# A change to a kernel

A Trainium2 kernel in Tile for eight cores. Each change is traced through the code before it is run; then its result is given, and at the end why.

## The inputs

From the reference program:

~~~python
kernel_name = 'mk_hybrid_d1_jaxref_r8_3efc69'
~~~

The reference program's inputs, by name, type and shape, before any split over the cores:

~~~text
L0_attn_a_x: bfloat16 [16, 256, 128]
L0_attn_a_Wq: bfloat16 [128, 128]
L0_attn_a_bq: bfloat16 [128]
L0_attn_a_Wk: bfloat16 [128, 128]
L0_attn_a_bk: bfloat16 [128]
L0_attn_a_Wv: bfloat16 [128, 128]
L0_attn_a_bv: bfloat16 [128]
L0_attn_a_Wo: bfloat16 [128, 128]
L0_attn_a_bo: bfloat16 [128]
L0_attn_a_nrope_freq: bfloat16 [1]
L0_attn_b_attn_w: bfloat16 [384, 128]
L0_attn_b_attn_b: bfloat16 [384]
L0_attn_b_out_w: bfloat16 [128, 128]
L0_attn_b_out_b: bfloat16 [128]
L0_ffn_w1_w: bfloat16 [512, 128]
L0_ffn_w1_s: bfloat16 [512]
L0_ffn_w2_w: bfloat16 [512, 128]
L0_ffn_w2_s: bfloat16 [512]
L0_ffn_h1_w: bfloat16 [512, 512]
L0_ffn_h1_s: bfloat16 [512]
L0_ffn_h2_w: bfloat16 [512, 512]
L0_ffn_h2_s: bfloat16 [512]
L0_ffn_w3_w: bfloat16 [128, 512]
L0_ffn_w3_s: bfloat16 [128]
~~~

## The kernel

This version passes the check below.

~~~python
import contextlib
import math
import numpy as np
import concourse.bass as bass
import concourse.tile as tile
from concourse import mybir
F32 = mybir.dt.float32
BF = mybir.dt.bfloat16
ACTF = mybir.ActivationFunctionType
ALU = mybir.AluOpType
PI = math.pi
EPS = 1e-5
BASE_FREQ = 10000.0
MIN_L = 1.0 - 17 / 100.0
SDT_L = (BASE_FREQ - MIN_L * BASE_FREQ) * 2.0
ROPE_SCALE = 2.0 * PI / 255.0
SET_EXP = "natural_log_exp_and_others"
SET_SILU = "silu_and_others"
SET_GELU = "gelu_and_others"
SET_EXP2 = "exp_and_others"
def input_shard_spec():
    c = ("core_a", "core_b", "hbm")
    spec = {"L0_attn_a_x": (c, None, None), "L0_attn_b_attn_w": (c, None), "L0_attn_b_out_w": (c, None)}
    c4 = ("core_a", "core_b")
    spec |= {"L0_ffn_h1_w": (c4, "hbm"), "L0_ffn_h2_w": (c4, "hbm"), "L0_ffn_w3_w": (None, c4)}
    spec |= {"L0_ffn_w1_w": (c4, None), "L0_ffn_w2_w": (c4, None)}
    for n in ("w1", "w2", "h1", "h2"):
        spec[f"L0_ffn_{n}_s"] = (c4,)
    return spec
def _consts():
    p = np.arange(128)
    d = p % 64
    spatial = d >= 32
    j = (d - 32) % 16
    c = np.zeros((128, 6), np.float32)
    c[:, 0] = np.where(spatial, -j / 16.0, 0.0)
    c[:, 1] = np.where(spatial, ROPE_SCALE, 0.0)
    for i in range(4):
        c[:, 2 + i] = p % 32 // 8 == i
    return c
def kernel(tc: tile.TileContext, ins: dict, outs: list) -> None:
    nc = tc.nc
    out = outs[0][:, :, :]
    PE, ACT, DVE, POOL = nc.tensor, nc.scalar, nc.vector, nc.gpsimd
    g = lambda n: ins["L0_" + n][tuple(slice(None) for _ in ins["L0_" + n].shape)]
    with contextlib.ExitStack() as es:
        cp = es.enter_context(tc.sbuf_pool(name="cp", bufs=1))
        wk = es.enter_context(tc.sbuf_pool(name="wk", bufs=2))
        pS = es.enter_context(tc.psum_pool(name="pS", bufs=4))
        pF = es.enter_context(tc.psum_pool(name="pF", bufs=3))
        pM = es.enter_context(tc.psum_pool(name="pM", bufs=1))
        def S_t(shape, dt=F32):
            return pS.tile(shape, dt, tag="S", name="psS")
        def F_t(shape, dt=F32):
            return pF.tile(shape, dt, tag="F", name="psF")
        Mb = pM.tile([128, 2, 256], F32, tag="M", name="psM")
        mc = [0]
        def M_t(shape, dt=F32):
            mc[0] += 1
            t = Mb[:, mc[0] % 2]
            if dt != F32:
                t = t.bitcast(dt)
            n = math.prod(shape[1:])
            t = t[0 : shape[0], 0:n]
            return t if len(shape) == 2 else t.rearrange("p (a b) -> p a b", b=shape[-1])
        last_act = [None]
        def chain(bi):
            if last_act[0] is not None:
                tc.add_manual_dep(
                    bi.ins, last_act[0],
                    mybir.DependencyInfo(mybir.DependencyClass.NoSync, mybir.DependencyReason.DATA),
                    reason="activation table order",
                )
            last_act[0] = bi.ins.name
            return bi
        act = lambda *a, **k: chain(ACT.activation(*a, **k))
        table = lambda n: chain(ACT.preload_act_table_set(n))
        table(SET_SILU)
        ident = cp.tile([128, 128], BF, name="ident")
        m01 = cp.tile([128, 128], BF, name="m01")
        ones = cp.tile([128, 512], BF, name="ones")
        bpi = cp.tile([128, 2], F32, name="bpi")
        eps = cp.tile([128, 1], F32, name="eps")
        nhalf = cp.tile([128, 2], F32, name="nhalf")
        wrot = cp.tile([128, 2, 128], BF, name="wrot")
        zb = cp.tile([128, 4, 128], BF, name="zb")
        zo = cp.tile([128, 2, 128], BF, name="zo")
        tio = cp.tile([128, 2, 128], F32, name="tio")
        DVE.memset(ones[:, 0:128], 1.0)
        DVE.memset(ones[:, 128:512], 1.0)
        DVE.memset(zb[:], 0.0)
        POOL.affine_select(ident[:], ones[:, 0:128], pattern=[[1, 128]], compare_op=ALU.is_equal, fill=0.0, base=0, channel_multiplier=-1)
        DVE.memset(bpi[:, 0:1], -PI / 2)
        DVE.memset(bpi[:, 1:2], -PI / 4)
        DVE.memset(eps[:], EPS)
        DVE.memset(nhalf[:], -0.5)
        DVE.memset(wrot[:], 0.0)
        DVE.memset(zo[:], 0.0)
        POOL.iota(tio[:], pattern=[[1, 2], [2, 128]], base=0, channel_multiplier=0, allow_small_or_imprecise_dtypes=True)
        warm = F_t([128, 512])
        for _ in range(8):
            PE.matmul(warm[:], ones[:, 0:128], ones[:], start=True, stop=True)
        frq = cp.tile([128, 1], BF, name="frq")
        cst = cp.tile([128, 6], F32, name="cst")
        ctab = nc.inline_tensor(_consts(), name="ctab")
        xin = cp.tile([128, 2, 2, 128], BF, name="xin")
        wa = cp.tile([128, 4, 128], BF, name="wa")
        rows = cp.tile([1, 8, 128], BF, name="rows")
        rw = cp.tile([128, 7, 128], BF, name="rw")
        rb = cp.tile([64, 128], BF, name="rb")
        sc16 = cp.tile([128, 5], BF, name="sc16")
        wdma = lambda i, n: nc.sync.dma_start(out=wa[:, i], in_=g("attn_a_" + n)[:, :])
        rdma = lambda dst, n, eng=POOL: eng.dma_start(out=dst, in_=g(n)[:].unsqueeze(0))
        sdma = lambda c, n, eng: eng.dma_start(out=sc16[:, c : c + 1], in_=g(f"ffn_{n}_s")[:].unsqueeze(1))
        xv = g("attn_a_x").rearrange("b (p j) e -> b p j e", j=2)
        nc.sync.dma_start(out=frq[:], in_=g("attn_a_nrope_freq")[:].partition_broadcast(128))
        nc.sync.dma_start(out=xin[:, 0], in_=xv[0])
        nc.sync.dma_start(out=cst[:], in_=ctab[:, :])
        nc.sync.dma_start(out=xin[:, 1], in_=xv[1])
        rdma(zb[0:1, 0], "attn_a_bq")
        rdma(zb[0:1, 1], "attn_a_bk")
        nc.sync.dma_start(out=rw[:, 0], in_=g("ffn_w1_w")[:, :])
        sdma(0, "w1", nc.sync)
        wdma(0, "Wq")
        wdma(1, "Wk")
        rdma(rows[0:1, 2], "attn_a_bv", nc.sync)
        rdma(rows[0:1, 3], "attn_a_bo", nc.sync)
        nc.sync.dma_start(out=rw[:, 1], in_=g("ffn_w2_w")[:, :])
        sdma(1, "w2", nc.sync)
        nc.sync.dma_start(out=rw[:, 2:4], in_=g("ffn_h1_w").rearrange("p (k i) -> p k i", k=2))
        sdma(2, "h1", nc.sync)
        wdma(2, "Wv")
        nc.sync.dma_start(out=rw[:, 4:6], in_=g("ffn_h2_w").rearrange("p (k i) -> p k i", k=2))
        sdma(3, "h2", nc.sync)
        nc.sync.dma_start(out=rw[:, 6], in_=g("ffn_w3_w")[:, :])
        sdma(4, "w3", nc.sync)
        nc.sync.dma_start(out=rb[0:48], in_=g("attn_b_attn_w")[:, :])
        nc.sync.dma_start(out=rb[48:64], in_=g("attn_b_out_w")[:, :])
        wdma(3, "Wo")
        def late_loads():
            ab = g("attn_b_attn_b").rearrange("(o h c d) -> o c h d", o=1, c=3, d=8)
            for c in range(3):
                nc.sync.dma_start(out=rows[:, 5 + c].rearrange("o (h d) -> o h d", d=8), in_=ab[:, c])
            rdma(rows[0:1, 4], "attn_b_out_b", nc.sync)
        class Norm:
            def __init__(self, X):
                self.X = X
                self.mv = wk.tile([128, 2, 2], F32, name="mv")
                self.rs = wk.tile([128, 2], F32, name="rs")
            def st(self):
                self.t = wk.tile([128, 2, 6], F32, name="st")
                for j in range(2):
                    DVE.bn_stats(self.t[:, j], self.X[:, j])
            def rstd(self, on_act=False):
                mv, rs = self.mv, self.rs
                for j in range(2):
                    DVE.bn_aggr(mv[:, j], self.t[:, j])
                if on_act:
                    act(rs[:], mv[:, :, 1], ACTF.Ln, bias=eps[:])
                    act(rs[:], rs[:], ACTF.Exp, scale=-0.5)
                else:
                    DVE.tensor_scalar(rs[:], mv[:, :, 1], EPS, None, op0=ALU.add)
                    POOL.tensor_tensor(rs[:], rs[:], nhalf[:], op=ALU.pow)
            def norm(self):
                self.xn = wk.tile([128, 2, 128], BF, name="xn")
                for j in range(2):
                    DVE.tensor_scalar(
                        self.xn[:, j], self.X[:, j], self.mv[:, j, 0:1], self.rs[:, j : j + 1],
                        op0=ALU.subtract, op1=ALU.mult,
                    )
            def T(self, natural=False):
                tp = M_t([128, 2, 128], BF)
                for j in range(2):
                    PE.transpose(tp[:, j], self.xn[:, j], ident[:])
                xT = wk.tile([128, 2, 128], BF, name="xT")
                if natural:
                    DVE.tensor_copy(xT[:].rearrange("p a b -> p (a b)").rearrange("p (t j) -> p j t", j=2), tp[:])
                else:
                    DVE.tensor_copy(xT[:], tp[:])
                return xT[:].rearrange("p a b -> p (a b)")
        mine = cp.tile([128, 960], BF, name="mine")
        PARTS = {"w": (0, 256), "h1": (256, 512), "h2": (512, 768), "b": (768, 960)}
        G = {n: cp.tile([128, 8, z - a], BF, name="g_" + n) for n, (a, z) in PARTS.items()}
        scf = cp.tile([128, 5], F32, name="scf")
        def w_scale(eng, c, a, z):
            eng.tensor_copy(scf[:, c : c + 1], sc16[:, c : c + 1])
            eng.tensor_scalar(rw[:, a:z], rw[:, a:z], scf[:, c : c + 1], 1.0, op0=ALU.mult, op1=ALU.mult)
        def w_part(n):
            a, z = PARTS[n]
            ps = S_t([128, z - a], BF)
            if n == "b":
                PE.transpose(ps[:, 0:128], rw[:, 6], ident[:])
                PE.transpose(ps[:, 128:192], rb[:], ident[0:64, 0:64])
            else:
                for i in range(2):
                    PE.transpose(ps[:, i * 128 : (i + 1) * 128], rw[:, a // 128 + i], ident[:])
            ACT.copy(mine[:, a:z], ps[:])
        def w_gather(cc):
            for i, (n, (a, z)) in enumerate(PARTS.items()):
                inc = cc.remote_dma_broadcast_einops(G[n][:], mine[:, a:z], remote_sem=cc.sems[i], repeat="R p f -> S p R f")
                cc.wait_inc(cc.sems[i], inc, acquire=[G[n][:]])
        def W(n, kt, o):
            if n[0] == "w":
                return G["w"][:, 2 * o, 0:128] if n == "w1" else G["w"][:, 2 * o, 128:256]
            return G[n][:, 2 * o + kt // 2, 128 * (kt % 2) : 128 * (kt % 2) + 128]
        w3T = lambda kt: G["b"][:, 2 * kt, 0:128]
        obT = lambda: G["b"][:, :, 176:192]
        Tb = cp.tile([128, 3, 128], BF, name="T_b")
        bcol = cp.tile([128, 8], BF, name="bcol")
        def bias_a():
            ps = S_t([128, 8])
            for i in (2, 3):
                PE.matmul(ps[:, i : i + 1], rows[0:1, i], ones[0:1, 0:1], start=True, stop=True)
            DVE.tensor_copy(bcol[:, 2:4], ps[:, 2:4])
            pr = S_t([1, 128])
            PE.matmul(pr[:], bcol[:, 2:3], wa[:, 3], start=True, stop=False)
            PE.matmul(pr[:], bcol[:, 3:4], ident[:], start=False, stop=True)
            DVE.tensor_copy(zo[0:1, 0], pr[:])
        bqk = cp.tile([128, 2], F32, name="bqk")
        mq = cp.tile([128, 4, 256], BF, name="mq")
        def prep_b():
            for c in range(3):
                ACT.copy(
                    Tb[:, c].rearrange("p (r h d) -> p r h d", r=8, d=8),
                    G["b"][:, :, 128:176].rearrange("p r (h c d) -> p c r h d", h=2, c=3)[:, c],
                )
            ps = S_t([128, 4])
            for i, r in enumerate((7, 4, 5, 6)):
                PE.matmul(ps[:, i : i + 1], rows[0:1, r], ones[0:1, 0:1], start=True, stop=True)
            DVE.tensor_copy(bcol[:, 4:6], ps[:, 0:2])
            DVE.tensor_copy(bqk[:], ps[:, 2:4])
            for i in range(4):
                POOL.tensor_scalar(mq[:, i], ones[:, 0:256], cst[:, 2 + i : 3 + i], 1.0, op0=ALU.mult, op1=ALU.mult)
            pr = S_t([1, 128])
            PE.matmul(pr[:], bcol[:, 4:5], obT(), start=True, stop=False)
            PE.matmul(pr[:], bcol[:, 5:6], ident[:], start=False, stop=True)
            DVE.tensor_copy(zo[0:1, 1], pr[:])
        sg = cp.tile([128, 4], F32, name="sg")
        s2 = cp.tile([128, 256], F32, name="s2")
        s4 = cp.tile([128, 256], F32, name="s4")
        c2 = cp.tile([128, 256], F32, name="c2")
        c4 = cp.tile([128, 256], F32, name="c4")
        CS = cp.tile([128, 2, 256], BF, name="CS")
        tv = tio[:].rearrange("p a b -> p (a b)")
        X0 = [xin[:, b] for b in range(2)]
        def rot(eng, dst, src):
            v = dst.rearrange("p i (h s d) -> p (i h) s d", h=2, s=4)
            s = src.rearrange("p i (h s d) -> p (i h) s d", h=2, s=4)
            eng.tensor_scalar(v[:, :, 2], s[:, :, 3], -1.0, None, op0=ALU.mult)
            eng.tensor_copy(v[:, :, 3], s[:, :, 2])
        def out_proj(oT, W, z, X, natural):
            ps = M_t([128, 2, 128])
            ov = oT.rearrange("p (t j) -> p j t", j=2) if natural else oT.rearrange("p (j t) -> p j t", j=2)
            for j in range(2):
                PE.matmul(ps[:, j], ones[:, 0:128], z, start=True, stop=False)
                PE.matmul(ps[:, j], ov[:, j], W, start=False, stop=True)
            X1 = wk.tile([128, 2, 128], F32, name="X1", bufs=6)
            DVE.tensor_tensor(X1[:], ps[:], X[:], op=ALU.add)
            return X1
        class AttnA:
            def __init__(self, b, X):
                self.b, self.X, self.ln = b, X, Norm(X)
                self.pool = S_t if b else F_t
                self.ev, self.r = [], []
                self.V = wk.tile([128, 2, 2, 65], BF, name="Va")
                DVE.memset(self.V[:, :, :, 64:65], 1.0)
            def T(self):
                self.xT = self.ln.T()
            def qk(self):
                for i in range(2):
                    ps = self.pool([128, 2, 256])
                    for r, w in ((0, wa), (1, wrot)):
                        PE.matmul(ps[:, r], zb[:, 2 * r + i], ones[:, 0:256], start=True, stop=False)
                        PE.matmul(ps[:, r], w[:, i], self.xT, start=False, stop=True)
                    ev = wk.tile([128, 2, 256], BF, name=f"ev{i}")
                    chain(ACT.copy(ev[:], ps[:]))
                    self.ev.append(ev)
            def v(self):
                pv = self.pool([128, 2, 2, 64])
                for kt in range(2):
                    PE.matmul(
                        pv[:, kt].rearrange("p h d -> p (h d)"), self.xT[:, kt * 128 : (kt + 1) * 128], wa[:, 2],
                        start=True, stop=True,
                    )
                chain(ACT.copy(self.V[:, :, :, 0:64], pv[:]))
            def rope(self):
                for i in range(2):
                    ev = self.ev[i]
                    DVE.tensor_tensor(ev[:], ev[:], CS[:], op=ALU.mult)
                    r = wk.tile([128, 256], BF, name=f"qk{i}")
                    DVE.tensor_tensor(r[:], ev[:, 0], ev[:, 1], op=ALU.add)
                    self.r.append(r)
            def scores(self, h):
                q, k = self.r
                if h == 0:
                    self.P = wk.tile([128, 2, 2, 256], BF, name="Pa")
                sp = self.pool([128, 2, 256])
                sl = slice(64 * h, 64 * h + 64)
                for kt in range(2):
                    PE.matmul(sp[:, kt], k[sl, kt * 128 : (kt + 1) * 128], q[sl, :], start=True, stop=True)
                act(self.P[:, h], sp[:], ACTF.Exp, scale=0.125)
            def av(self):
                po = self.pool([128, 2, 2, 65])
                for t in range(2):
                    for h in range(2):
                        for kt in range(2):
                            PE.matmul(
                                po[:, t, h], self.P[:, h, kt, t * 128 : (t + 1) * 128], self.V[:, kt, h],
                                start=kt == 0, stop=kt == 1,
                            )
                rc = wk.tile([128, 2, 2, 1], F32, name="rca")
                DVE.reciprocal(rc[:], po[:, :, :, 64:65])
                self.o = wk.tile([128, 4, 64], BF, name="oa")
                DVE.tensor_tensor(
                    self.o[:], po[:, :, :, 0:64].rearrange("p t h d -> p (t h) d"),
                    rc[:].rearrange("p t h o -> p (t h) o").to_broadcast([128, 4, 64]), op=ALU.mult,
                )
            def tr(self):
                tp = M_t([128, 2, 128], BF)
                for t in range(2):
                    PE.transpose(tp[:, t], self.o[:, 2 * t : 2 * t + 2].rearrange("p h d -> p (h d)"), ident[:])
                self.oT = wk.tile([128, 256], BF, name="oTa")
                DVE.tensor_copy(self.oT[:], tp[:].rearrange("p t q -> p (t q)"))
            def proj(self):
                return out_proj(self.oT[:], wa[:, 3], zo[:, 0], self.X, False)
        class Ffn:
            def __init__(self, b, X, pool, last=None, tanh=False):
                self.b, self.X, self.pool, self.last, self.tanh = b, X, pool, last, tanh
                self.p1, self.p2, self.ph = [None] * 2, [None] * 2, {}
                self.ln = Norm(X)
            def T(self):
                self.xT = self.ln.T()
            def up(self, hf):
                if hf == 0:
                    self.h = wk.tile([128, 4, 256], BF, name="h0")
                for n, ll in (("w1", self.p1), ("w2", self.p2)):
                    ps = ll[hf] = self.pool([128, 2, 256])
                    for oo in range(2):
                        o = 2 * hf + oo
                        PE.matmul(ps[:, oo], W(n, 0, o), self.xT, start=True, stop=True)
            def silu(self, hf):
                hs = self.h[:, 2 * hf : 2 * hf + 2]
                p1, p2 = self.p1[hf], self.p2[hf]
                if self.tanh:
                    th = wk.tile([128, 2, 256], F32, name="th")
                    s = wk.tile([128, 2, 256], F32, name="s1")
                    act(th[:], p1[:], ACTF.Tanh, scale=0.5)
                    DVE.scalar_tensor_tensor(s[:], th[:], 1.0, p1[:], op0=ALU.add, op1=ALU.mult)
                    DVE.scalar_tensor_tensor(hs, s[:], 0.5, p2[:], op0=ALU.mult, op1=ALU.mult)
                else:
                    s = wk.tile([128, 2, 256], BF, name="s0")
                    act(s[:], p1[:], ACTF.Silu)
                    DVE.tensor_tensor(hs, s[:], p2[:], op=ALU.mult)
            def mm(self, n, o):
                if o % 2 == 0:
                    self.ph[o // 2] = self.pool([128, 2, 256])
                ps = self.ph[o // 2]
                for kt in range(4):
                    PE.matmul(ps[:, o % 2], W(n, kt, o), self.h[:, kt], start=kt == 0, stop=kt == 3)
            def gelu(self, n, hf):
                if hf == 0:
                    self.hn = wk.tile([128, 4, 256], BF, name="h_" + n)
                act(self.hn[:, 2 * hf : 2 * hf + 2], self.ph[hf][:], ACTF.Gelu)
                if hf == 1:
                    self.h = self.hn
            def w3(self):
                ps = M_t([128, 2, 128])
                for j in range(2):
                    for kt in range(4):
                        PE.matmul(ps[:, j], self.h[:, kt, j * 128 : (j + 1) * 128], w3T(kt), start=kt == 0, stop=kt == 3)
                if self.last is not None:
                    DVE.tensor_tensor(self.last, ps[:], self.X[:], op=ALU.add)
                else:
                    X1 = wk.tile([128, 2, 128], F32, name="X1", bufs=6)
                    DVE.tensor_tensor(X1[:], ps[:], self.X[:], op=ALU.add)
                    return X1
        mb = m01[:].unsqueeze(1).to_broadcast([128, 4, 128])
        class AttnB:
            def __init__(self, b, X):
                self.b, self.X, self.ln = b, X, Norm(X)
            def T(self):
                self.xT = self.ln.T(True)
            def qk(self):
                self.qm = wk.tile([128, 4, 256], BF, name="qm")
                self.P0 = wk.tile([128, 4, 4, 256], BF, name="P0")
                self.P1 = wk.tile([128, 4, 4, 128], BF, name="P1")
                self.kk = wk.tile([128, 256], BF, name="kb")
                self.qs = wk.tile([128, 256], BF, name="qs")
                ps = F_t([128, 2, 256])
                for r in (0, 1):
                    PE.matmul(ps[:, r], Tb[:, r], self.xT, start=True, stop=True)
                DVE.tensor_scalar(self.qs[:], ps[:, 0], bqk[:, 0:1], None, op0=ALU.add)
                DVE.tensor_scalar(self.kk[:], ps[:, 1], bqk[:, 1:2], None, op0=ALU.add)
            def qmask(self, half):
                sl = slice(2 * half, 2 * half + 2)
                DVE.tensor_tensor(
                    self.qm[:, sl], self.qs[:].unsqueeze(1).to_broadcast([128, 2, 256]), mq[:, sl], op=ALU.mult,
                )
            def v(self):
                pv = F_t([128, 2, 128])
                for kt in range(2):
                    PE.matmul(pv[:, kt], self.xT[:, kt * 128 : (kt + 1) * 128], Tb[:, 2], start=True, stop=True)
                self.V = wk.tile([128, 2, 16, 9], BF, name="Vb")
                POOL.memset(self.V[:, :, :, 8:9], 1.0)
                DVE.tensor_copy(self.V[:, :, :, 0:8], pv[:].rearrange("p t (h d) -> p t h d", d=8))
            def s(self, n):
                jp, n = divmod(n, 6)
                j = 2 * jp + n % 2
                i2 = n // 2
                sl = slice(32 * j, 32 * j + 32)
                k, qm = self.kk, self.qm
                if i2 < 2:
                    ps = S_t([128, 2, 256])
                    PE.matmul(ps[:], k[sl, 0:128], qm[sl, 2 * i2 : 2 * i2 + 2, :], start=True, stop=True)
                    act(self.P0[:, j, 2 * i2 : 2 * i2 + 2], ps[:], ACTF.Exp, scale=1.0 / math.sqrt(8.0))
                else:
                    ps = S_t([128, 4, 128])
                    PE.matmul(ps[:], k[sl, 128:256], qm[sl, :, 128:256], start=True, stop=True)
                    act(self.P1[:, j], ps[:], ACTF.Exp, scale=1.0 / math.sqrt(8.0))
            def m(self, n):
                jp, n = divmod(n, 6)
                j = 2 * jp + n % 2
                i2 = n // 2
                if i2 < 2:
                    pv0 = self.P0[:, j, 2 * i2 : 2 * i2 + 2, 0:128]
                    POOL.affine_select(pv0, pv0, pattern=[[0, 2], [1, 128]], compare_op=ALU.is_ge, fill=0.0, base=0, channel_multiplier=-1)
                else:
                    DVE.tensor_tensor(self.P1[:, j], self.P1[:, j], mb, op=ALU.mult)
            def av(self, j):
                if j == 0:
                    self.po = F_t([128, 2, 16, 9])
                po, P0, P1, V = self.po, self.P0, self.P1, self.V
                for i in range(4):
                    h = 4 * j + i
                    for t in range(2):
                        PE.matmul(po[:, t, h], P0[:, j, i, t * 128 : (t + 1) * 128], V[:, 0, h], start=True, stop=t == 0)
                        if t == 1:
                            PE.matmul(po[:, t, h], P1[:, j, i], V[:, 1, h], start=False, stop=True)
            def div(self):
                rc = wk.tile([128, 2, 16, 1], F32, name="rcb")
                DVE.reciprocal(rc[:], self.po[:, :, :, 8:9])
                self.o = wk.tile([128, 2, 16, 8], BF, name="ob")
                DVE.tensor_tensor(
                    self.o[:].rearrange("p t h d -> p (t h) d"),
                    self.po[:, :, :, 0:8].rearrange("p t h d -> p (t h) d"),
                    rc[:].rearrange("p t h o -> p (t h) o").to_broadcast([128, 32, 8]),
                    op=ALU.mult,
                )
            def tr(self):
                tp = M_t([128, 2, 128], BF)
                for t in range(2):
                    PE.transpose(tp[:, t], self.o[:, t].rearrange("p h d -> p (h d)"), ident[:])
                self.oT = wk.tile([128, 256], BF, name="oTb")
                DVE.tensor_copy(self.oT[:], tp[:].rearrange("p t q -> p (t q)"))
            def proj(self):
                return out_proj(self.oT[:], obT(), zo[:, 1], self.X, True)
        y = cp.tile([128, 2, 256], BF, name="y")
        every = cp.tile([128, 2, 8, 256], BF, name="every")
        ALL4 = {mybir.EngineType.DVE, mybir.EngineType.Pool, mybir.EngineType.PE, mybir.EngineType.Activation}
        pool_order = contextlib.ExitStack()
        pool_order.enter_context(tc.manual_schedule(engines=ALL4))
        def fill(n):
            warm = F_t([128, 512])
            for _ in range(n):
                PE.matmul(warm[:], ones[:, 0:128], ones[:], start=True, stop=True)
        act(sg[:, 0:1], frq[:], ACTF.Tanh, scale=0.5)
        A = [AttnA(b, X0[b]) for b in range(2)]
        DVE.tensor_scalar(sg[:, 0:1], sg[:, 0:1], 0.5 * SDT_L, 0.5 * SDT_L + MIN_L * BASE_FREQ, op0=ALU.mult, op1=ALU.add)
        POOL.tensor_tensor(sg[:, 1:2], sg[:, 0:1], cst[:, 0:1], op=ALU.pow)
        A[0].ln.st()
        A[0].ln.rstd()
        DVE.tensor_scalar(sg[:, 2:3], sg[:, 1:2], cst[:, 1:2], 0.5, op0=ALU.mult, op1=ALU.mult)
        DVE.tensor_scalar(sg[:, 3:4], sg[:, 1:2], cst[:, 1:2], 0.25, op0=ALU.mult, op1=ALU.mult)
        act(s2[:], tv, ACTF.Sin, bias=bpi[:, 0:1], scale=sg[:, 2:3])
        act(s4[:], tv, ACTF.Sin, bias=bpi[:, 1:2], scale=sg[:, 3:4])
        act(c2[:], s2[:], ACTF.Square)
        table(SET_EXP)
        A[1].ln.st()
        A[0].ln.norm()
        A[1].ln.rstd()
        rot(DVE, zb[0:1, 2:4], zb[0:1, 0:2])
        A[0].T()
        rot(DVE, wrot[:], wa[:, 0:2])
        A[0].qk()
        A[1].ln.norm()
        POOL.tensor_tensor(c4[:], s4[:], s4[:], op=ALU.mult)
        DVE.tensor_scalar(CS[:, 0], c2[:], 2.0, -1.0, op0=ALU.mult, op1=ALU.add)
        DVE.tensor_scalar(c4[:], c4[:], 4.0, -2.0, op0=ALU.mult, op1=ALU.add)
        A[1].T()
        DVE.tensor_tensor(CS[:, 1], c4[:], s2[:], op=ALU.mult)
        with tc.collective(replica_groups=[list(range(8))], shared_outs=[t[:] for t in G.values()], sems=4) as cc:
            w_scale(POOL, 0, 0, 1)
            w_scale(POOL, 1, 1, 2)
            w_scale(POOL, 2, 2, 4)
            w_scale(POOL, 3, 4, 6)
            w_scale(POOL, 4, 6, 7)
            A[1].qk()
            A[0].v()
            A[0].rope()
            A[0].scores(0)
            A[0].scores(1)
            w_part("w")
            A[1].v()
            A[1].rope()
            A[1].scores(0)
            A[1].scores(1)
            w_part("h1")
            bias_a()
            w_part("h2")
            w_part("b")
            w_gather(cc)
        POOL.affine_select(m01[:], ones[:, 0:128], pattern=[[1, 128]], compare_op=ALU.is_ge, fill=0.0, base=0, channel_multiplier=-1)
        late_loads()
        A[0].av()
        A[0].tr()
        F0 = Ffn(0, A[0].proj(), S_t)
        A[1].av()
        F0.ln.st()
        F0.ln.rstd(True)
        table(SET_SILU)
        A[1].tr()
        F0.ln.norm()
        F1 = Ffn(1, A[1].proj(), F_t)
        F0.T()
        F1.ln.st()
        F1.ln.rstd()
        F0.up(0)
        F0.up(1)
        F1.ln.norm()
        F0.silu(0)
        F1.T()
        F0.silu(1)
        F1.up(0)
        F1.up(1)
        F1.silu(0)
        F1.silu(1)
        table(SET_GELU)
        for o in range(4):
            F0.mm("h1", o)
            if o % 2:
                F0.gelu("h1", o // 2)
        F1.mm("h1", 0)
        F1.mm("h1", 1)
        F1.gelu("h1", 0)
        prep_b()
        for o in range(4):
            F0.mm("h2", o)
            if o % 2:
                F0.gelu("h2", o // 2)
        F1.mm("h1", 2)
        F1.mm("h1", 3)
        F1.gelu("h1", 1)
        B0 = AttnB(0, F0.w3())
        B0.ln.st()
        B0.ln.rstd()
        for o in range(4):
            F1.mm("h2", o)
            if o % 2:
                F1.gelu("h2", o // 2)
        table(SET_EXP2)
        B0.ln.norm()
        B0.T()
        B0.qk()
        B0.qmask(0)
        B1 = AttnB(1, F1.w3())
        B0.qmask(1)
        B0.s(0)
        B0.s(1)
        B0.s(2)
        B0.s(3)
        B0.v()
        B1.ln.st()
        B1.ln.rstd()
        for n in range(4):
            B0.m(n)
        B0.s(4)
        B0.s(5)
        B1.ln.norm()
        B1.T()
        B0.s(6)
        B0.s(7)
        B1.qk()
        B1.qmask(0)
        B0.m(4)
        B0.m(5)
        B1.qmask(1)
        B1.v()
        B0.m(6)
        B0.m(7)
        B0.s(8)
        B0.s(9)
        B0.av(0)
        B0.s(10)
        B0.s(11)
        B0.av(1)
        B0.m(8)
        B0.m(9)
        B0.m(10)
        B0.m(11)
        B1.s(0)
        B1.s(1)
        B1.s(2)
        B1.s(3)
        B0.av(2)
        B1.m(0)
        B1.m(1)
        B1.s(4)
        B1.s(5)
        B0.av(3)
        B0.div()
        B1.m(2)
        B1.m(3)
        B1.s(6)
        B0.tr()
        B1.s(7)
        G0 = Ffn(0, B0.proj(), F_t, y[:, 0].rearrange("p (j e) -> p j e", j=2), True)
        B1.m(4)
        B1.m(5)
        G0.ln.st()
        G0.ln.rstd()
        B1.s(8)
        B1.s(9)
        B1.av(0)
        B1.m(6)
        B1.m(7)
        G0.ln.norm()
        G0.T()
        B1.s(10)
        B1.s(11)
        B1.av(1)
        B1.m(8)
        B1.m(9)
        G0.up(0)
        B1.m(10)
        B1.m(11)
        table(SET_GELU)
        G0.silu(0)
        B1.av(2)
        B1.av(3)
        B1.div()
        G0.up(1)
        B1.tr()
        G1 = Ffn(1, B1.proj(), S_t, y[:, 1].rearrange("p (j e) -> p j e", j=2), True)
        G1.ln.st()
        G1.ln.rstd()
        G0.silu(1)
        G1.ln.norm()
        G0.mm("h1", 0)
        G0.mm("h1", 1)
        G0.gelu("h1", 0)
        G1.T()
        G0.mm("h1", 2)
        G0.mm("h1", 3)
        G0.gelu("h1", 1)
        G1.up(0)
        G1.up(1)
        G1.silu(0)
        G1.silu(1)
        for o in range(4):
            G0.mm("h2", o)
            if o % 2:
                G0.gelu("h2", o // 2)
        for o in range(4):
            G1.mm("h1", o)
            if o % 2:
                G1.gelu("h1", o // 2)
        G0.w3()
        for o in range(4):
            G1.mm("h2", o)
            if o % 2:
                G1.gelu("h2", o // 2)
        G1.w3()
        pool_order.close()
        ov = out.rearrange("(r b) (p j) e -> p b r (j e)", b=2, j=2)
        with tc.collective(replica_groups=[list(range(8))], shared_outs=[every[:]], sems=2) as cc:
            for b in range(2):
                inc = cc.remote_dma_broadcast_einops(every[:, b], y[:, b], remote_sem=cc.sems[b], repeat="R p f -> S p R f")
                cc.wait_inc(cc.sems[b], inc, acquire=[every[:, b]])
        for b in range(2):
            nc.sync.dma_start(out=ov[:, b], in_=every[:, b])
~~~

## The check

Each version is built for the chip and then run in the instruction-level simulator with its race detector on. The run must end, and the outputs must be finite and agree with the reference within bounds. A version can fail by a data race, a semaphore race, a deadlock, NaN or inf, wrong values, a read of memory that it has not written, or a refusal by the build. The simulator fills memory that was never written with NaN and refuses most reads of bytes that still belong to an earlier tile. Tile gives a tile its slot at its first write; tiles of one tag take their slots in the order in which the code first writes them, while other ready work may be reordered; a deadlock over slots is found when the kernel is built. The race detector takes semaphore waits and drains, with what follows from them, as order. Queue order serves between TensorE's matmuls and transposes, except in the row-tile case below; on another engine it does not order a compute instruction's write after an earlier compute instruction's read, whatever the distance. It also counts as data races, when nothing orders them, two engines on one PSUM bank and 32-partition quadrant, reads included; two matmuls from different row tiles of one tiling mode into one bank and quadrant; and two Pool instructions in which different Q7 cores both read or both write the same 16 partitions, the cores being counted from each operand's start partition. A wait on an engine's compute instruction covers its earlier compute instructions. Most reads of SBUF or PSUM bytes last written under another tensor's name are refused, padding included.

## Change 1, to the kernel above

~~~diff
--- before.py
+++ after.py
@@ -32,11 +32,12 @@
     d = p % 64
     spatial = d >= 32
     j = (d - 32) % 16
-    c = np.zeros((128, 6), np.float32)
+    c = np.zeros((128, 10), np.float32)
     c[:, 0] = np.where(spatial, -j / 16.0, 0.0)
     c[:, 1] = np.where(spatial, ROPE_SCALE, 0.0)
     for i in range(4):
         c[:, 2 + i] = p % 32 // 8 == i
+        c[:, 6 + i] = p // 32 == i
     return c
 def kernel(tc: tile.TileContext, ins: dict, outs: list) -> None:
     nc = tc.nc
@@ -63,6 +64,9 @@
             n = math.prod(shape[1:])
             t = t[0 : shape[0], 0:n]
             return t if len(shape) == 2 else t.rearrange("p (a b) -> p a b", b=shape[-1])
+        def fill(ps, n):
+            for _ in range(n):
+                PE.matmul(ps, ones[:, 0:128], ones[:, 0:256], start=True, stop=True)
         last_act = [None]
         def chain(bi):
             if last_act[0] is not None:
@@ -101,7 +105,7 @@
         for _ in range(8):
             PE.matmul(warm[:], ones[:, 0:128], ones[:], start=True, stop=True)
         frq = cp.tile([128, 1], BF, name="frq")
-        cst = cp.tile([128, 6], F32, name="cst")
+        cst = cp.tile([128, 10], F32, name="cst")
         ctab = nc.inline_tensor(_consts(), name="ctab")
         xin = cp.tile([128, 2, 2, 128], BF, name="xin")
         wa = cp.tile([128, 4, 128], BF, name="wa")
@@ -217,7 +221,7 @@
             PE.matmul(pr[:], bcol[:, 3:4], ident[:], start=False, stop=True)
             DVE.tensor_copy(zo[0:1, 0], pr[:])
         bqk = cp.tile([128, 2], F32, name="bqk")
-        mq = cp.tile([128, 4, 256], BF, name="mq")
+        mq = cp.tile([128, 8, 256], BF, name="mq")
         def prep_b():
             for c in range(3):
                 ACT.copy(
@@ -229,7 +233,7 @@
                 PE.matmul(ps[:, i : i + 1], rows[0:1, r], ones[0:1, 0:1], start=True, stop=True)
             DVE.tensor_copy(bcol[:, 4:6], ps[:, 0:2])
             DVE.tensor_copy(bqk[:], ps[:, 2:4])
-            for i in range(4):
+            for i in range(8):
                 POOL.tensor_scalar(mq[:, i], ones[:, 0:256], cst[:, 2 + i : 3 + i], 1.0, op0=ALU.mult, op1=ALU.mult)
             pr = S_t([1, 128])
             PE.matmul(pr[:], bcol[:, 4:5], obT(), start=True, stop=False)
@@ -284,22 +288,23 @@
                     )
                 chain(ACT.copy(self.V[:, :, :, 0:64], pv[:]))
             def rope(self):
-                for i in range(2):
-                    ev = self.ev[i]
+                for ev in self.ev:
                     DVE.tensor_tensor(ev[:], ev[:], CS[:], op=ALU.mult)
+                for i, ev in enumerate(self.ev):
                     r = wk.tile([128, 256], BF, name=f"qk{i}")
                     DVE.tensor_tensor(r[:], ev[:, 0], ev[:, 1], op=ALU.add)
                     self.r.append(r)
-            def scores(self, h):
+            def scores(self, h, pre=0):
                 q, k = self.r
                 if h == 0:
                     self.P = wk.tile([128, 2, 2, 256], BF, name="Pa")
                 sp = self.pool([128, 2, 256])
                 sl = slice(64 * h, 64 * h + 64)
+                fill(sp[:, 0], pre)
                 for kt in range(2):
                     PE.matmul(sp[:, kt], k[sl, kt * 128 : (kt + 1) * 128], q[sl, :], start=True, stop=True)
                 act(self.P[:, h], sp[:], ACTF.Exp, scale=0.125)
-            def av(self):
+            def av(self, pre=0):
                 po = self.pool([128, 2, 2, 65])
                 for t in range(2):
                     for h in range(2):
@@ -330,11 +335,12 @@
                 self.ln = Norm(X)
             def T(self):
                 self.xT = self.ln.T()
-            def up(self, hf):
+            def up(self, hf, pre=0):
                 if hf == 0:
                     self.h = wk.tile([128, 4, 256], BF, name="h0")
                 for n, ll in (("w1", self.p1), ("w2", self.p2)):
                     ps = ll[hf] = self.pool([128, 2, 256])
+                    fill(ps[:, 0], pre if n == "w1" else 0)
                     for oo in range(2):
                         o = 2 * hf + oo
                         PE.matmul(ps[:, oo], W(n, 0, o), self.xT, start=True, stop=True)
@@ -351,10 +357,11 @@
                     s = wk.tile([128, 2, 256], BF, name="s0")
                     act(s[:], p1[:], ACTF.Silu)
                     DVE.tensor_tensor(hs, s[:], p2[:], op=ALU.mult)
-            def mm(self, n, o):
+            def mm(self, n, o, pre=0):
                 if o % 2 == 0:
                     self.ph[o // 2] = self.pool([128, 2, 256])
                 ps = self.ph[o // 2]
+                fill(ps[:, o % 2], pre)
                 for kt in range(4):
                     PE.matmul(ps[:, o % 2], W(n, kt, o), self.h[:, kt], start=kt == 0, stop=kt == 3)
             def gelu(self, n, hf):
@@ -386,16 +393,20 @@
                 self.P1 = wk.tile([128, 4, 4, 128], BF, name="P1")
                 self.kk = wk.tile([128, 256], BF, name="kb")
                 self.qs = wk.tile([128, 256], BF, name="qs")
-                ps = F_t([128, 2, 256])
-                for r in (0, 1):
-                    PE.matmul(ps[:, r], Tb[:, r], self.xT, start=True, stop=True)
-                DVE.tensor_scalar(self.qs[:], ps[:, 0], bqk[:, 0:1], None, op0=ALU.add)
-                DVE.tensor_scalar(self.kk[:], ps[:, 1], bqk[:, 1:2], None, op0=ALU.add)
-            def qmask(self, half):
+                self.km = wk.tile([128, 4, 256], BF, name="km")
+                pk = F_t([128, 256])
+                PE.matmul(pk[:], Tb[:, 1], self.xT, start=True, stop=True)
+                pq = F_t([128, 256])
+                PE.matmul(pq[:], Tb[:, 0], self.xT, start=True, stop=True)
+                DVE.tensor_scalar(self.kk[:], pk[:], bqk[:, 1:2], None, op0=ALU.add)
+                if self.b:
+                    DVE.tensor_scalar(self.qs[:], pq[:], bqk[:, 0:1], None, op0=ALU.add)
+                else:
+                    act(self.qs[:], pq[:], ACTF.Identity, bias=bqk[:, 0:1])
+            def mask(self, which, half):
                 sl = slice(2 * half, 2 * half + 2)
-                DVE.tensor_tensor(
-                    self.qm[:, sl], self.qs[:].unsqueeze(1).to_broadcast([128, 2, 256]), mq[:, sl], op=ALU.mult,
-                )
+                dst, src, m = (self.km, self.kk, mq[:, 4:8]) if which else (self.qm, self.qs, mq[:, 0:4])
+                DVE.tensor_tensor(dst[:, sl], src[:].unsqueeze(1).to_broadcast([128, 2, 256]), m[:, sl], op=ALU.mult)
             def v(self):
                 pv = F_t([128, 2, 128])
                 for kt in range(2):
@@ -404,23 +415,18 @@
                 POOL.memset(self.V[:, :, :, 8:9], 1.0)
                 DVE.tensor_copy(self.V[:, :, :, 0:8], pv[:].rearrange("p t (h d) -> p t h d", d=8))
             def s(self, n):
-                jp, n = divmod(n, 6)
-                j = 2 * jp + n % 2
-                i2 = n // 2
-                sl = slice(32 * j, 32 * j + 32)
-                k, qm = self.kk, self.qm
+                j, i2 = divmod(n, 3)
+                k, qm = self.km[:, j], self.qm
                 if i2 < 2:
                     ps = S_t([128, 2, 256])
-                    PE.matmul(ps[:], k[sl, 0:128], qm[sl, 2 * i2 : 2 * i2 + 2, :], start=True, stop=True)
+                    PE.matmul(ps[:], k[:, 0:128], qm[:, 2 * i2 : 2 * i2 + 2, :], start=True, stop=True)
                     act(self.P0[:, j, 2 * i2 : 2 * i2 + 2], ps[:], ACTF.Exp, scale=1.0 / math.sqrt(8.0))
                 else:
                     ps = S_t([128, 4, 128])
-                    PE.matmul(ps[:], k[sl, 128:256], qm[sl, :, 128:256], start=True, stop=True)
+                    PE.matmul(ps[:], k[:, 128:256], qm[:, :, 128:256], start=True, stop=True)
                     act(self.P1[:, j], ps[:], ACTF.Exp, scale=1.0 / math.sqrt(8.0))
             def m(self, n):
-                jp, n = divmod(n, 6)
-                j = 2 * jp + n % 2
-                i2 = n // 2
+                j, i2 = divmod(n, 3)
                 if i2 < 2:
                     pv0 = self.P0[:, j, 2 * i2 : 2 * i2 + 2, 0:128]
                     POOL.affine_select(pv0, pv0, pattern=[[0, 2], [1, 128]], compare_op=ALU.is_ge, fill=0.0, base=0, channel_multiplier=-1)
@@ -459,10 +465,6 @@
         ALL4 = {mybir.EngineType.DVE, mybir.EngineType.Pool, mybir.EngineType.PE, mybir.EngineType.Activation}
         pool_order = contextlib.ExitStack()
         pool_order.enter_context(tc.manual_schedule(engines=ALL4))
-        def fill(n):
-            warm = F_t([128, 512])
-            for _ in range(n):
-                PE.matmul(warm[:], ones[:, 0:128], ones[:], start=True, stop=True)
         act(sg[:, 0:1], frq[:], ACTF.Tanh, scale=0.5)
         A = [AttnA(b, X0[b]) for b in range(2)]
         DVE.tensor_scalar(sg[:, 0:1], sg[:, 0:1], 0.5 * SDT_L, 0.5 * SDT_L + MIN_L * BASE_FREQ, op0=ALU.mult, op1=ALU.add)
@@ -473,21 +475,20 @@
         DVE.tensor_scalar(sg[:, 3:4], sg[:, 1:2], cst[:, 1:2], 0.25, op0=ALU.mult, op1=ALU.mult)
         act(s2[:], tv, ACTF.Sin, bias=bpi[:, 0:1], scale=sg[:, 2:3])
         act(s4[:], tv, ACTF.Sin, bias=bpi[:, 1:2], scale=sg[:, 3:4])
-        act(c2[:], s2[:], ACTF.Square)
+        act(c4[:], s4[:], ACTF.Square, scale=2.0)
         table(SET_EXP)
         A[1].ln.st()
+        POOL.tensor_tensor(c2[:], s2[:], s2[:], op=ALU.mult)
         A[0].ln.norm()
         A[1].ln.rstd()
         rot(DVE, zb[0:1, 2:4], zb[0:1, 0:2])
         A[0].T()
         rot(DVE, wrot[:], wa[:, 0:2])
         A[0].qk()
+        DVE.tensor_scalar(CS[:, 0], c2[:], 2.0, -1.0, op0=ALU.mult, op1=ALU.add)
+        DVE.scalar_tensor_tensor(CS[:, 1], c4[:], -2.0, s2[:], op0=ALU.add, op1=ALU.mult)
         A[1].ln.norm()
-        POOL.tensor_tensor(c4[:], s4[:], s4[:], op=ALU.mult)
-        DVE.tensor_scalar(CS[:, 0], c2[:], 2.0, -1.0, op0=ALU.mult, op1=ALU.add)
-        DVE.tensor_scalar(c4[:], c4[:], 4.0, -2.0, op0=ALU.mult, op1=ALU.add)
         A[1].T()
-        DVE.tensor_tensor(CS[:, 1], c4[:], s2[:], op=ALU.mult)
         with tc.collective(replica_groups=[list(range(8))], shared_outs=[t[:] for t in G.values()], sems=4) as cc:
             w_scale(POOL, 0, 0, 1)
             w_scale(POOL, 1, 1, 2)
@@ -497,24 +498,24 @@
             A[1].qk()
             A[0].v()
             A[0].rope()
-            A[0].scores(0)
+            A[0].scores(0, 2)
             A[0].scores(1)
             w_part("w")
             A[1].v()
             A[1].rope()
-            A[1].scores(0)
+            bias_a()
+            A[1].scores(0, 3)
             A[1].scores(1)
             w_part("h1")
-            bias_a()
+            A[0].av()
             w_part("h2")
             w_part("b")
             w_gather(cc)
         POOL.affine_select(m01[:], ones[:, 0:128], pattern=[[1, 128]], compare_op=ALU.is_ge, fill=0.0, base=0, channel_multiplier=-1)
         late_loads()
-        A[0].av()
         A[0].tr()
+        A[1].av()
         F0 = Ffn(0, A[0].proj(), S_t)
-        A[1].av()
         F0.ln.st()
         F0.ln.rstd(True)
         table(SET_SILU)
@@ -524,7 +525,7 @@
         F0.T()
         F1.ln.st()
         F1.ln.rstd()
-        F0.up(0)
+        F0.up(0, 6)
         F0.up(1)
         F1.ln.norm()
         F0.silu(0)
@@ -561,78 +562,82 @@
         B0.ln.norm()
         B0.T()
         B0.qk()
-        B0.qmask(0)
         B1 = AttnB(1, F1.w3())
-        B0.qmask(1)
-        B0.s(0)
-        B0.s(1)
-        B0.s(2)
-        B0.s(3)
-        B0.v()
+        B0.mask(1, 0)
+        B0.mask(0, 0)
+        B0.mask(0, 1)
         B1.ln.st()
+        B0.mask(1, 1)
         B1.ln.rstd()
         for n in range(4):
-            B0.m(n)
+            B0.s(n)
+        B0.v()
+        B0.m(0)
+        B0.m(1)
+        B0.m(2)
+        B0.m(3)
         B0.s(4)
+        B0.m(4)
+        B1.ln.norm()
         B0.s(5)
-        B1.ln.norm()
         B1.T()
         B0.s(6)
+        B0.m(5)
+        B1.qk()
         B0.s(7)
-        B1.qk()
-        B1.qmask(0)
-        B0.m(4)
-        B0.m(5)
-        B1.qmask(1)
-        B1.v()
+        B1.mask(1, 0)
+        B1.mask(0, 0)
         B0.m(6)
         B0.m(7)
         B0.s(8)
+        B1.v()
+        B0.av(0)
+        B1.mask(0, 1)
+        B0.m(8)
+        B1.mask(1, 1)
         B0.s(9)
-        B0.av(0)
         B0.s(10)
+        B0.m(9)
+        B0.m(10)
         B0.s(11)
         B0.av(1)
-        B0.m(8)
-        B0.m(9)
-        B0.m(10)
         B0.m(11)
         B1.s(0)
         B1.s(1)
         B1.s(2)
-        B1.s(3)
         B0.av(2)
         B1.m(0)
         B1.m(1)
+        B1.s(3)
+        B1.m(2)
         B1.s(4)
         B1.s(5)
         B0.av(3)
         B0.div()
-        B1.m(2)
         B1.m(3)
+        B1.m(4)
         B1.s(6)
+        B1.s(7)
         B0.tr()
-        B1.s(7)
+        B1.m(5)
+        B1.s(8)
         G0 = Ffn(0, B0.proj(), F_t, y[:, 0].rearrange("p (j e) -> p j e", j=2), True)
-        B1.m(4)
-        B1.m(5)
-        G0.ln.st()
-        G0.ln.rstd()
-        B1.s(8)
-        B1.s(9)
         B1.av(0)
         B1.m(6)
         B1.m(7)
+        G0.ln.st()
+        G0.ln.rstd()
+        B1.s(9)
+        B1.m(8)
+        B1.s(10)
         G0.ln.norm()
+        B1.s(11)
+        B1.m(9)
+        B1.m(10)
         G0.T()
-        B1.s(10)
-        B1.s(11)
         B1.av(1)
-        B1.m(8)
-        B1.m(9)
+        B1.m(11)
         G0.up(0)
-        B1.m(10)
-        B1.m(11)
         table(SET_GELU)
         G0.silu(0)
         B1.av(2)
~~~

### Trace

1. Hunks in order.
   - `_consts`: 6 to 10 columns. `cst`: [128,10]. `mq`: [128,8,256]. The `prep_b` loop runs to 8.
   - New `fill(ps, n)` writes dummy matmuls into a caller's PSUM tile. The old `fill(n)` is removed.
   - `rope`: loop split. `scores`, `up` and `mm` gain `pre`, which fills the `S`/`F` tile; `av` gains it unused.
   - `AttnB.qk`: two `F` tiles `pk`, `pq`, a new `km` (wk, 2 slots), and `qs` by ACT for b=0.
   - `qmask` becomes `mask(which, half)`. `s` and `m` use `divmod(n, 3)` and K=128.
   - Rope tables: `c4` by ACT, `c2` by POOL, `CS` earlier.
   - Driver: `bias_a`, `A[0].av`, `A[1].av` moved; `fill` counts 2, 3, 6; B-phase reordered.

2. Constants. `c[:, 6 + i] = p // 32 == i` for i=0..3 fills columns 6..9. The loop reads `cst[:, 2 + i : 3 + i]`, at i=0 column 2, at i=4 column 6, at i=7 columns 9:10, inside the width of 10. The DMA `cst[:]` from `ctab[:, :]` has matching shapes. `mq[:, 0:4]` is the old head mask and `mq[:, 4:8]` is the block mask. All eight slices are written before a mask reads them.

3. Does the full-K score equal the old one? Old: K=32 rows of block j. New: `km[:, j]` is `kk` where p//32==j, else 0; `qm[:, i]` is `qs` where p%32//8==i. The product over 128 rows keeps the 8 rows with both, head 4j+i. `av` uses `h = 4 * j + i`. Values agree, and zero times a finite number adds nothing. `kk` and `qs` are written in full, so no NaN enters. Output is 2*256 or 4*128 = 512 fp32, one bank.

4. Index runs. n=0: j=0, i2=0, `P0[:,0,0:2]`. n=5: j=1, i2=2, `P1[:,1]`. n=11: j=3, i2=2. `m` decodes the same way. `av(j)` needs s and m of 3j..3j+2.
   - B0: s0-3, m0-3, s4, m4, s5, s6, m5, s7, m6, m7, s8, av0, m8, s9, s10, m9, m10, s11, av1, m11, then av2, av3. av0 needs m0-2, av1 needs m3-5, av2 needs m6-8, av3 needs m9-11: each is earlier.
   - B1: s0-2, m0, m1, s3, m2, s4, s5, m3, m4, s6, s7, m5, s8, av0, m6, m7, s9, m8, s10, s11, m9, m10, av1, m11, av2, av3. Every m follows its s and precedes its av.

5. Masks before scores. B0 makes km half 0, qm halves 0 and 1, km half 1, all ahead of `B0.s(0)`. B1's last, `B1.mask(1, 1)`, stands before `B1.s(0)`. `s(2)` reads all four qm slices, and they exist. Operands are SBUF bf16 starting at partition 0, so the cross-quadrant DVE hang is not met.

6. `act(self.qs[:], pq[:], ACTF.Identity, bias=bqk[:, 0:1])`. Which table is active? `table(SET_EXP2)` precedes `B0.qk` in the chain. Page "ScalarE: Activation LUTs" of the Trainium skill says the cheap functions, copy and identity in kind, are filler in every set. The bias is an fp32 [128,1] column copied in `prep_b`, and the write goes to SBUF. `pk` and `pq` are separate tiles, so separate banks; the DVE read of one and the ACT read of the other do not meet.

7. Rope tables. ACT gives c4 = (2*s4)^2 = 4*s4^2; DVE gives (c4 - 2)*s2. Old: (4*s4^2 - 2)*s2. Equal. c2 = s2*s2 on POOL replaces Square, and CS0 = 2*c2-1 is unchanged. Square was used under this same table. POOL waits on s2, then runs A[1]'s pow; nothing before it on ACT waits on that pow. Both `CS` halves are written before `A[0].rope`.

8. `fill` inside `scores(0, 2)`: full 128-row matmuls write `sp[:, 0]`, then K=64 at row tile 0 writes the same bytes. Is this a row-tile race? The check names different row tiles of one tiling mode. The fill is the full array, the score a 64-row tile at row 0, so the modes differ and queue order serves. `w_part("b")` likewise sends a 128-row and then a 64-row transpose into one bank. Only `scores(0)` has a fill; h=1, at row 64, has its own bank. The later `start=True` overwrites, so the 128.0 values do not survive. Within `up(0, 6)` everything is full-array: six fills, then overwrite. `ones[:, 0:256]` is written and matches N=256.

9. S slots (4), by first write: A1.qk 1,2; w 3; A1.v 4; bias ps 5, pr 6; A1.scores 7,8; h1 9; h2 10; b 11; A1.av 12; F0.up 13-16. A tile has a slot at the latest once all tiles up to the fourth before it are released: for 5 that is 1 (ACT copy, earlier); for 6, up to 2; for 7, up to 3 (ACT copy in `w_part`); for 8, up to 4; for 9, up to 5 (DVE copy in `bias_a`); for 12, up to 8; for 13, up to 9. All releases stand earlier in text. `bias_a`'s DVE copies follow A1.rope, whose inputs come from ACT copies already issued, so no loop forms.

10. F slots (3). A0: qk 2,3; v 4; scores 5,6; av 7 needs 4, released. F1.up takes 8-11: tile 11 needs 8, freed by the ACT read in `F1.silu(0)`, which does not wait for tile 11. B phase: F1 h1 12,13; h2 14,15; B0 pk 16, pq 17, v 18; B1 pk 19, pq 20, v 21; B0 po 22; B1 po 23; G0.up(0) 24,25. 16 needs 13, 17 needs 14, 18 needs 15: earlier gelus. 19 needs 16 (kk); 20 needs 17 (ACT qs); 21 needs 18 (V copy); 22 needs 19; 23 needs 20; 24 needs 21; 25 needs 22, freed by `B0.div()`, placed before. G0.up(1) 26 needs 24, freed by `G0.silu(0)`, placed before. No cycle.

11. wk tags. mv, rs, st, xn, xT run A0, A1, F0, F1, B0, B1, G0, G1, two slots. B1.T needs F1.xT done (F1.up); G0.T needs B0.xT done, last read in `B0.v`, earlier. `A[1].ln.norm` moved later is still the second xn. rca, oa and oTa have two users each. X1 has six users for six slots. `km` has two users and two slots. Growth is about 6 KiB, far below the limit: the large tiles (G 15 KiB, P0 and P1 24 KiB, every 8 KiB) leave wide room.

12. `Mb` halves: T, tr, out_proj and w3 write one half and read it at once in program order. `A[1].av` between `A[0].tr` and `A[0].proj` uses S, not Mb. `zo[0:1, 0]` is written in `bias_a`, before `A[0].proj`.

13. Names: no call of the old `fill(n)` or `qmask` remains. `fill` closes over `ones`, bound before any call. `k[:, 0:128]` slices the [128,256] view `km[:, j]`.

14. Weighing. No fault found. The riskiest access is the full-array `fill(sp[:, 0], pre)` ahead of the 64-row score matmuls in the same bank, closed by the single row tile that `sl = slice(64 * h, 64 * h + 64)` gives each `sp` and by the differing mode. Next is the F rotation, closed by `B0.div()` before `G0.up(0)`. The forecast is a pass.

Verdict before the run: it passes the check (chance of passing: 88 in 100).

### Result

The version passed the check.

## Why change 1 passed

A near version read memory that it had not written, or went out of bounds:

~~~text
concourse.bass_interp.WorkerFailure: Worker process crashed during simulation: 1 (exit code 1), 2 (exit code 1), 3 (exit code 1), 4 (exit code 1), 5 (exit code 1), 6 (exit code 1), 7 (exit code 1), 8 (exit code 1)
Worker 1 raised RuntimeError: Attempt to read data for sbuf tensor P0_624 (id: 99) accessed memory that's uninitialized
(The other workers' errors are in this exception's `raised`, and on stderr.)
~~~

From that version to this one:

~~~diff
--- before.py
+++ after.py
@@ -577,6 +577,6 @@
         B0.m(2)
         B0.m(3)
+        B0.s(4)
         B0.m(4)
-        B0.s(4)
         B1.ln.norm()
         B0.s(5)
~~~

The easiest place to break is the hand-interleaved order of `B0.s(n)` and `B0.m(n)`. With `j, i2 = divmod(n, 3)`, n=4 gives j=1, i2=1. `B0.s(4)` is the call whose `act(self.P0[:, j, 2 * i2 : 2 * i2 + 2], ...)` writes `P0[:, 1, 2:4]`. `B0.m(4)` then runs `POOL.affine_select(pv0, pv0, ...)` in place on columns 0:128 of the same two heads. `B0.s(3)` wrote only `P0[:, 1, 0:2]`, so nothing else supplies those bytes. The line that keeps it right is `B0.s(4)` standing directly before `B0.m(4)`.

The near version has the two lines swapped and is otherwise the same. Its message names tensor `P0_624` as read while uninitialized. The message gives no instruction, but the two swapped lines are the whole difference and every other reader of those bytes still stands after `B0.s(4)`, so the reader is the select of `B0.m(4)`. The deciding rule is the check's: memory must be written before it is read. Dependencies follow the order in which the code issues accesses, so a read issued before its only writer has nothing to wait for. Had that version gone on, the later exponential would also have overwritten the masked part with unmasked scores (not run).

On a chip. No chip run of this version is shown, and a pass in the simulator leaves that open.

The trace in hindsight. The forecast was right. Step 4 decided it: it decodes `divmod(n, 3)` and lists B0's calls with "s4, m4" in that order, which matches the code. For B0 its closing sentence speaks of `av` only; the statement that every m follows its s is made for B1 alone. Step 14 ranks the PSUM `fill` as the riskiest access and leaves out the s/m order that the near version broke. The result settles, for the simulator, the full-array `fill` before the 64-row score matmuls, and, for the build, the `S` and `F` slots and the acceptance of `ACTF.Identity`.

To carry over. When a hand-scheduled sequence of producers and in-place consumers is renumbered and interleaved anew, decode every index and check, for each batch separately, that the call writing a slice stands before the call that masks it.
